# A change to a kernel

A Trainium2 kernel in raw Bass. Each change is traced through the code before it is run; then its result is given, and at the end why.

## The inputs

From the reference program:

~~~python
kernel_name = 'mk_decoder_postln_d1_seqx_r8_6158b8'
~~~

The reference program's inputs, by name, type and shape:

~~~text
x: float32 [32, 64, 128]
ctx_1024: float32 [32, 64, 128]
L0_attn_in_proj_w: float32 [384, 128]
L0_attn_in_proj_b: float32 [384]
L0_attn_out_proj_w: float32 [128, 128]
L0_attn_out_proj_b: float32 [128]
L0_xattn_Wq: float32 [128, 128]
L0_xattn_bq: float32 [128]
L0_xattn_Wk: float32 [128, 128]
L0_xattn_bk: float32 [128]
L0_xattn_Wv: float32 [128, 128]
L0_xattn_bv: float32 [128]
L0_xattn_Wo: float32 [128, 128]
L0_xattn_bo: float32 [128]
L0_ffn_sW1: float32 [1, 128, 512]
L0_ffn_sb1: float32 [1, 512]
L0_ffn_sW2: float32 [1, 512, 128]
L0_ffn_sb2: float32 [1, 128]
L0_ffn_rW1: float32 [15, 128, 256]
L0_ffn_rb1: float32 [15, 256]
L0_ffn_rW2: float32 [15, 256, 128]
L0_ffn_rb2: float32 [15, 128]
L0_ffn_gW: float32 [128, 15]
L0_ffn_gb: float32 [15]
~~~

## The kernel

This version passes the check below. Parts that the changes do not touch are left out, as marked.

~~~python
from contextlib import ExitStack
import concourse.bass as bass
from concourse import mybir
F32 = mybir.dt.float32
I32 = mybir.dt.int32
BF16 = mybir.dt.bfloat16
ALU = mybir.AluOpType
ACT = mybir.ActivationFunctionType
AX_X = mybir.AxisListType.X
P = 128
E = 128
S, B = 32, 64
T = S * B
NG = T // P
NC = 4
# ... lines 16 to 19 left out
EPS = 1e-5
# ... lines 21 to 32 left out
NE = 15
FE = 256
NX = NE + 2
TOPK = 3
EW = FE + 2 * E + 2
ROOM = T + P
NT = (TOPK * T + NE * (P - 1)) // P
TABLE = NT + -NT % 4
NL = NC + 2
RUNS = NL * NE
SOON = (NC - 1) * 4 * TOPK
NB = 8
NY = 4
# ... lines 46 to 52 left out
def build(nc, x_t, x_n, ctx_k, ctx_v, w_pack, c_pack, b_row, e_w, e_b2, g_w, g_b, k_row, out):
# ... lines 54 to 56 left out
    y_srt = nc.dram_tensor("y_srt", [NT * P, E], I32).ap()
    with ExitStack() as ctx:
        def sb(name, shape, dt=F32):
            return ctx.enter_context(nc.sbuf_tensor(name, shape, dt))
        def sem(name):
            return ctx.enter_context(nc.semaphore(name))
        psum = ctx.enter_context(nc.psum_tensor("psum", [P, 8 * 512], F32))
        bank = [psum[:, 512 * i:512 * i + 512] for i in range(8)]
# ... lines 65 to 80 left out
        probs = sb("probs", [P, 3, 512])
# ... lines 82 to 97 left out
        expert_w = sb("expert_w", [P, NX, EW])
# ... lines 99 to 104 left out
        ends = sb("ends", [P, NE], I32)
        gate_cols = sb("gate_cols", [P, NG, TOPK])
        route_in = sb("route_in", [P, 4, NE + 8])
        route_exp = sb("route_exp", [P, 4, NE + TOPK])
# ... lines 109 to 111 left out
        slot = sb("slot", [P, NG * TOPK], mybir.dt.uint32)
        totals = sb("totals", [P, NL, NE])
        more_sum = sb("more_sum", [P, NL + 1, NE])
        run_end = sb("run_end", [P, NL, NE])
# ... lines 116 to 118 left out
        t_data = sb("t_data", [P, 32], I32)
        late_f = sb("late_f", [1, LATE])
        used_f = sb("used_f", [1, NC + 1, TABLE // 2])
        done_at = sb("done_at", [1, NC + 1])
        half_most = sb("half_most", [1, 2])
        run_off = sb("run_off", [P, NL, NE])
        y_slot = sb("y_slot", [P, NG * TOPK], mybir.dt.uint32)
        t_late = sb("t_late", [1, LATE], I32)
        t_landed = sb("t_landed", [1, NC + 1, NY], I32)
# ... lines 128 to 137 left out
        mean_var3 = probs[:, 2, NG * 6:NG * 8].rearrange("p (g a) -> p g a", g=NG)
        rstd3 = probs[:, 2, NG * 8:NG * 9]
        nmean3 = probs[:, 2, NG * 9:NG * 10]
        var_eps3 = probs[:, 2, NG * 10:NG * 11]
        newton3 = probs[:, 2, NG * 11:NG * 12]
        selected = probs[:, 0, 0:4 * TOPK * NE].rearrange("p (a b) -> p a b", b=NE)
        gates = probs[:, 1, 0:NG * (NE + 1)].rearrange("p (g e) -> p g e", g=NG)
        ctx_room = expert_w[:, 0:6, 0:512]
# ... lines 146 to 153 left out
        o = NG * TOPK * P
# ... lines 155 to 158 left out
        one_hot = v_blocks_room[:, o:o + NG * TOPK * NE].rearrange("p (c n e) -> p c n e", c=NC, e=NE)
        o += NG * TOPK * NE
        mapped = v_blocks_room[:, o:o + 12 * 3 * NE].rearrange("p (n a e) -> p n a e", a=3, e=NE)
        o += 12 * 3 * NE
        moved = v_blocks_room[:, o:o + 36].rearrange("p (n a) -> p n a", a=3)
        o += 36
        y_map = v_blocks_room[:, o:o + NC * 3 * NE].rearrange("p (c a e) -> p c a e", a=3, e=NE)
# ... lines 166 to 174 left out
        x2T = ctxT_k[:, :, :, :].rearrange("p o a b -> p (o a b)")
        gatesT = ctx_kv_room[:, 3072:3072 + 2 * P].rearrange("p (a b) -> p a b", a=2)
        h_shared = [xT[:, :].rearrange("p (a b c) -> p a b c", a=2, b=2),
# ... lines 178 to 180 left out
        x_tile = k_heads_room[:, 0:NB * E].rearrange("p (a b) -> p a b", a=NB)
        o = NB * E
# ... lines 183 to 186 left out
        y_tile = k_heads_room[:, o:o + NB * E].rearrange("p (a b) -> p a b", a=NB)
# ... lines 188 to 239 left out
        s_routed = sem("s_routed")
# ... lines 241 to 250 left out
        s_landed = sem("s_landed")
        s_x_tile = [sem(f"s_x_tile{k}") for k in range(NB)]
# ... lines 253 to 257 left out
        s_tile_out = sem("s_tile_out")
        s_y_tile = sem("s_y_tile")
        s_y_stored = [sem(f"s_y_stored{k}") for k in range(NY)]
        s_y_got = [sem(f"s_y_got{c}") for c in range(NC - 1)]
# ... lines 262 to 267 stand in the diff
        s_nmean3 = sem("s_nmean3")
        s_gates = sem("s_gates")
        s_gates_turned = sem("s_gates_turned")
        s_gatesT = sem("s_gatesT")
        s_acc = sem("s_acc")
# ... lines 273 to 275 left out
        s_ln3 = sem("s_ln3")
# ... lines 277 to 315 left out
        SCALE1 = float(D) ** -0.5
        SCALE2 = float(E) ** -0.5
        CTX_EARLY = 5
        LAST_BANK = (7, 1, 2, 3)
# ... lines 320 to 326 stand in the diff
        def tile_weights(t):
            return stage[:, t % NS, :]
        def shared_bank(k, a):
            return bank[2 * (k % 2) + a]
# ... lines 331 to 334 left out
        def _(sp):
# ... lines 336 to 387 left out
            sp.dma_start(expert_w[:, :, :], e_w.rearrange("x p f -> p x f")).then_inc(s_expert_w, 16)
# ... lines 389 to 391 left out
            for e in range(0, NE, 4):
                k = min(4, NE - e)
                ends_of = nc.values_load_multi_w_load_instructions(
                    ends[0:1, e:e + k], engines=[SP], min_val=0, max_val=NE * ROOM - P,
                    skip_runtime_bounds_check_because="an expert has room for every token")[1]
                for j in range(k):
                    sp.dma_start(x_srt[bass.ds(ends_of[j], P), :], pad[:, :]).then_inc(s_filled, 16)
            late_rows = 16 * (1 + TOPK * NG - SOON)
            sp.wait_ge(s_late, 1)
            def rows_of(k):
                return sp.value_load(t_late[0:1, k:k + 1], min_val=16, max_val=late_rows)
            def x_row_of(t):
                return nc.values_load_multi_w_load_instructions(
                    tile_of(t, 0), engines=[SP], min_val=0, max_val=NE * ROOM,
                    skip_runtime_bounds_check_because="the table ends at the last tile's row")[1]
            def x_loaded(t, rows):
                if t < 4 * LATE:
                    if t % 4 == 0:
                        sp.wait_ge(s_late_rows, late_at)
# ... lines 411 to 422 stand in the diff
            sp.wait_ge(s_filled, 16 * (NE + 1))
            sp.wait_ge(s_scattered, 16 * (SOON - 1))
            for t in range(NB):
                if t == 4:
# ... lines 427 to 429 left out
            for t in range(NT):
                if t + NB < NT:
                    if t % 4 == 0:
                        if t + NB < 4 * LATE:
                            late_at = rows_of((t + NB) // 4)
# ... lines 435 to 442 stand in the diff
            sp.wait_ge(s_final_v, 1)
            store(sp, NC - 1, 3)
            sp.wait_ge(s_out, 16 * NC * PAIRS)
        @block.tensor
        def _(pe):
            pe.wait_ge(s_ones, 1)
            for _ in range(6):
                pe.matmul(bank[7][:, :], ones[:, :], ones[:, :].unsqueeze(1).broadcast_to([P, 4, P]), start=True, stop=True)
# ... lines 451 to 466 left out
            def proj_q(c):
# ... lines 468 to 470 left out
                first = P if c == 0 else 0
                pe.matmul(bank[0][:, first:512], weights[:, W_Q:W_Q + E], xT[:, 512 * c + first:512 * c + 512],
                          start=True, stop=True).then_inc(s_q_proj, 1)
            def proj_k(c):
# ... lines 475 to 477 left out
                first = P if c == 0 else 0
                pe.matmul(bank[1][:, first:512], weights[:, W_K:W_K + E], xT[:, 512 * c + first:512 * c + 512],
# ... lines 480 to 501 left out
            def subtract_max(g):
                pe.wait_ge(s_maxes, g + 1)
                pe.matmul(bank[2 + g % 2][:, :], neg_id[:, :], maxes[:, g % 2, :].unsqueeze(2).broadcast_to([P, 16, 32]),
# ... lines 505 to 589 left out
            def subtract_max2(p):
                pe.wait_ge(s_maxes2, p + 1)
                for k in range(2):
                    mm = pe.matmul(bank[2 * (p % 2) + k], neg_id[:, :], maxes2[:, p % 2, :].unsqueeze(1).unsqueeze(3).broadcast_to([P, 2, B, 4]),
# ... lines 594 to 639 left out
            def logits(c):
                bk = chain_bank(c, (s_logits_shifted, 2 * c + 1))
                for j in range(4):
                    g = 4 * c + j
                    mm = pe.matmul(bk[:, 16 * j:16 * j + NE], x2T[:, P * g:P * g + P], router_w[:, :], start=True, stop=True)
# ... lines 645 to 665 left out
            def shared_in(k):
# ... lines 667 to 671 left out
                if k >= 2:
                    pe.wait_ge(s_h_shared, 2 * (k - 1))
                for a in range(2):
                    pe.matmul(shared_bank(k, a), expert_w[:, NE + h, P * a:P * a + P], x2T[:, 512 * c:512 * c + 512],
# ... lines 676 to 684 stand in the diff
                    pe.wait_ge(s_h_shared, 4 * c + 4)
                    pe.wait_ge(s_gatesT, c // 2 + 1)
                    if c == 0:
                        pe.wait_ge(s_b2, 16)
                    if c == 1:
                        pe.wait_ge(s_acc, 1)
                    if c == 2:
                        pe.wait_ge(s_selected, NC - 1)
                    if c == NC - 1:
                        pe.wait_ge(s_ends, 2)
                        pe.wait_ge(s_landed, 1)
                    pe.matmul(bank[SHARED_BANK[c]][:, :], gatesT[:, c // 2, :], b2_blocks[:, c % 2, :], start=True, stop=False,
                              skip_group_check=True)
                o = bank[SHARED_BANK[c]][:, E * j:E * j + E]
                for k in range(2 * c, 2 * c + 2):
                    for a in range(2):
                        mm = pe.matmul(o, h_shared[c % 2][:, k % 2, a, P * j:P * j + P],
                                       expert_w[:, NE + k % 2, FE + E * a:FE + E * a + E], start=False,
                                       stop=(k % 2 == 1 and a == 1), skip_group_check=True)
                if j == 3:
                    mm.then_inc(s_shared_out, 1)
# ... lines 706 to 868 left out
            shared_out(0, 0)
            logits(3)
            shared_out(0, 1)
            shared_out(0, 2)
            ranks(3)
            shared_out(0, 3)
# ... lines 875 to 877 left out
            shared_out(1, 0)
            shared_out(1, 1)
            shared_out(1, 2)
            shared_out(1, 3)
            gates_turned(1)
            def tile_turned(t):
                pe.wait_ge(s_x_tile[t % NB], 16 * (t // NB + 1))
                if t >= 2:
                    pe.wait_ge(s_x_tileT, t - 1)
                pe.transpose(bank[t % 2][:, 0:P], x_tile[:, t % NB, :], ident).then_inc(s_tile_turned, 1)
# ... lines 888 to 896 left out
            def tile_out(t):
                pe.wait_ge(s_h_tile, t + 1)
                if t >= 2:
                    pe.wait_ge(s_y_tile, t - 1)
# ... lines 901 to 907 left out
            for i in range(NT + 2):
                if i < NT:
                    tile_turned(i)
                if 1 <= i < NT + 1:
                    tile_in(i - 1)
                if i == 2:
                    pe.wait_ge(s_acc, 2)
# ... lines 915 to 932 stand in the diff
            def q_masked(c):
                act.wait_ge(s_q_proj, c + 1)
                if c >= 2:
                    act.wait_ge(s_scores, 4 * (c - 1))
                first = 4 if c == 0 else 0
                for h in range(4):
                    a = act.activation(q_heads[:, c % 2, first:16, 32 * h:32 * h + 32],
                                       bank[0][:, :].rearrange("p (b s) -> p b s", s=S)[:, first:16, :], ACT.Identity,
# ... lines 941 to 971 left out
            def v_out(c):
                act.wait_ge(s_v_proj, c + 1)
                act.copy(v_rows[:, 4 * c:4 * c + 4, :].rearrange("p g e -> p (g e)"), bank[6 + c % 2][:, :]).then_inc(s_v_rows, 1)
            def x1T_by_octet(c):
                if c == NC - 1:
                    for j in range(4):
                        act.wait_ge(s_x1_turned, c + j + 1)
                        a = act.copy(x1T_out[:, c, :, j, :, :],
# ... lines 980 to 983 left out
                for n in range(2):
                    a = act.copy(x1T_out[:, c, n, :, :, :],
# ... lines 986 to 1024 left out
            def u2_out(p):
# ... lines 1026 to 1030 left out
                for b in range(2):
                    a = act.copy(dst[:, b, j, :, :, :],
                                 bank[6 + p % 2][:, 128 * b:128 * b + 128].rearrange("p (h j i) -> p h j i", h=2, j=16))
                a.then_inc(s_out_cols, 1)
            def x2T_out(c):
                act.wait_ge(s_x2_turned, c + 1)
                act.copy(x2T[:, 512 * c:512 * c + 512], bank[CHAIN_BANK[c]]).then_inc(s_x2T, 1)
# ... lines 1038 to 1045 left out
            def orT_out(c):
# ... lines 1047 to 1049 left out
                act.copy(o_rowsT[:, c % 2, :], bank[CHAIN_BANK[c]]).then_inc(s_o_rowsT, 1)
            def gates_out(h):
                act.wait_ge(s_gates_turned, h + 1)
                act.copy(gatesT[:, h, :], bank[7][:, P * h:P * h + P]).then_inc(s_gatesT, 1)
            def shared_gelu_late(n):
                k, a = 6 + n // 2, n % 2
# ... lines 1056 to 1062 stand in the diff
                    act.wait_ge(s_shared_psum, 2 * k + a + 1)
                    if k == 2 and a == 0:
                        act.wait_ge(s_out_rows, OCT)
                    if k >= 4 and a == 0:
                        act.wait_ge(s_shared_out, k // 2 - 1)
                    act.activation(h_shared[k // 2 % 2][:, k % 2, a, :], shared_bank(k, a), ACT.Gelu,
                                   bias=expert_w[:, NE + k % 2, EW - 2 + a:EW - 1 + a]).then_inc(s_h_shared, 1)
# ... lines 1070 to 1189 left out
            def applied3(first, count, half):
                act.wait_ge(s_nmean3, half)
                for g in range(first, first + count):
                    act.activation(acc[:, g, :], acc[:, g, :], ACT.Identity, bias=nmean3[:, g:g + 1],
                                   scale=rstd3[:, g:g + 1]).then_inc(s_final, 1)
            def root3(g0, g1, n):
                act.wait_ge(s_last_var, n)
                act.activation(rstd3[:, g0:g1], rstd3[:, g0:g1], ACT.Sqrt).then_inc(s_rstd3, 1)
            for i in range(NT + 1):
                if i < NT:
# ... lines 1200 to 1203 left out
                    for a in range(2):
                        ins = act.activation(h_tile[:, t % 2, a, :], bank[2 + t % 2][:, P * a:P * a + P], ACT.Gelu,
                                             bias=tile_weights(t)[:, EW - 2 + a:EW - 1 + a])
                    ins.then_inc(s_h_tile, 1)
                if i >= 1:
# ... lines 1209 to 1225 stand in the diff
            dve.memset(v_blocks[:, 0:B // 4, :].rearrange("p b e -> p (b e)"), 0.0).then_inc(s_v_zero, 1)
            dve.wait_ge(s_const, 16)
            dve.tensor_tensor(bias_q_masked[:, :], m_hg, bias_cols[:, 0:1].broadcast_to([P, 4]), ALU.mult)
            dve.tensor_tensor(bias_k_masked[:, :], m_h4, bias_cols[:, 1:2].broadcast_to([P, 4]), ALU.mult).then_inc(s_prep, 1)
            dve.memset(mean_var2[:, :, :, 2:3], EPS)
            dve.memset(more_sum[:, 0, :], 0.0)
# ... lines 1232 to 1234 left out
            dve.memset(run_data[:, 0, RUNS:RUNS + 1], float(NE * ROOM))
# ... lines 1236 to 1238 left out
            def k_masked_first():
                dve.wait_ge(s_prep, 2)
                dve.wait_ge(s_first_proj, 2)
                for h in range(4):
                    ins = dve.tensor_scalar(k_heads[:, 0, h, 0:P], bank[5][:, 0:P], m_h4[:, h:h + 1], bias_k_masked[:, h:h + 1],
                                            ALU.mult, ALU.add)
                ins.then_inc(s_k_start, 1)
                dve.wait_ge(s_k_proj, 1)
                for h in range(4):
                    ins = dve.tensor_scalar(k_heads[:, 0, h, P:512], bank[1][:, P:512], m_h4[:, h:h + 1],
                                            bias_k_masked[:, h:h + 1], ALU.mult, ALU.add)
                ins.then_inc(s_k_heads, 1)
            def ctx_out(i):
# ... lines 1252 to 1258 left out
                if h == 0:
                    dve.tensor_tensor(ctx_row[:, 0, :].rearrange("p (j h d) -> p j h d", j=16, h=4),
                                      bk.rearrange("p (h j d) -> p j h d", h=4, j=16),
                                      bias_rows[:, R_XK:R_XK + E].rearrange("p (j d) -> p j d", d=D).unsqueeze(2)
                                      .broadcast_to([P, 16, 4, D]), ALU.add).then_inc(s_ctx_row, 1)
                else:
                    dve.tensor_tensor(ctx_row[:, 1, :].rearrange("p (k d j) -> p k d j", k=2, d=D),
                                      bk.rearrange("p (k j d) -> p k d j", k=2, d=D),
                                      bias_rows[:, R_XV:R_XV + 2 * E].rearrange("p (j d) -> p d j", d=D).unsqueeze(1)
                                      .broadcast_to([P, 2, D, 32]), ALU.add).then_inc(s_ctx_row, 1)
# ... lines 1269 to 1315 left out
            def ln1_apply(c):
                dve.wait_ge(s_rstd1, 2 * (c + 1))
                for j in range(4):
                    dve.tensor_scalar(x1_pre[:, c % 2, j, :], x1_pre[:, c % 2, j, :], mean_var1[:, c % 2, j, 0:1],
                                      rstd1[:, c % 2, j:j + 1], ALU.subtract, ALU.mult).then_inc(s_x1, 1)
            def q_out(o):
# ... lines 1322 to 1324 left out
                dve.tensor_tensor(q_row.rearrange("p (j h d) -> p j h d", j=16, h=4),
                                  bank[4].rearrange("p (h j d) -> p j h d", h=4, j=16),
                                  bias_rows[:, R_XQ:R_XQ + E].rearrange("p (j d) -> p j d", d=D).unsqueeze(2)
                                  .broadcast_to([P, 16, 4, D]), ALU.add).then_inc(s_q_row, 1)
# ... lines 1329 to 1336 left out
            def q_masked_first(ms):
                dve.wait_ge(s_q_turned, 1)
                for h in range(2, 4):
                    ins = dve.tensor_scalar(q_heads2[:, 0, 64 * ms.start:64 * ms.stop, h].rearrange("p (m t) -> p m t", t=B),
                                            qT[:, 0, :].rearrange("p (t m) -> p m t", m=8)[:, ms, :], m_h4[:, h:h + 1],
                                            None, ALU.mult)
# ... lines 1343 to 1360 left out
            def head_sum(p):
# ... lines 1362 to 1367 left out
                elif p >= NORM_V + 2:
                    dve.wait_ge(s_probs2_v, p - 1 - NORM_V)
                dve.reciprocal(inv_sums2[:, p % 2, :], prob_sums2[:, p % 2, :]).then_inc(s_inv_sums2, 1)
            def normalise2_v(p):
                dve.wait_ge(s_inv_sums2, 2 * (p + 1))
                dve.tensor_tensor(probs2[:, p % 3, :].rearrange("p (t h) -> p t h", t=B),
                                  probs2[:, p % 3, :].rearrange("p (t h) -> p t h", t=B),
                                  inv_sums2[:, p % 2, :].unsqueeze(2).broadcast_to([P, B, 16]), ALU.mult).then_inc(s_probs2_v, 1)
# ... lines 1376 to 1392 left out
            def ln2_mean(c):
                dve.wait_ge(s_rstd2, c + 1)
                dve.scalar_tensor_tensor(out=nmean2[:, c % 2, :], in0=mean_var2[:, c % 2, :, 0], scalar=-1.0,
                                         in1=rstd2[:, c % 2, :], op0=ALU.mult, op1=ALU.mult).then_inc(s_nmean2, 1)
            step = [0]
            def routed(ins):
                step[0] += 1
                ins.then_inc(s_routed, 1)
                dve.wait_ge(s_routed, step[0])
            def route_top(c):
# ... lines 1403 to 1406 left out
                dve.tensor_tensor(route_in[:, :, 0:NE], bank[CHAIN_BANK[c]][:, 0:64].rearrange("p (g e) -> p g e", e=16)[:, :, 0:NE],
                                  router_b[:, :].unsqueeze(1).broadcast_to([P, 4, NE]), ALU.add).then_inc(s_logits_shifted, 1)
# ... lines 1409 to 1415 left out
                o4 = one_hot[:, c, :, :].rearrange("p (g k) e -> p g k e", k=TOPK)
                routed(dve.tensor_tensor(o4, row_consts[:, K_IOTA:K_IOTA + NE].unsqueeze(1).unsqueeze(1).broadcast_to([P, 4, TOPK, NE]),
                                         top_experts[:, :, 0:TOPK].unsqueeze(3).broadcast_to([P, 4, TOPK, NE]), ALU.is_equal))
# ... lines 1419 to 1423 left out
                dve.tensor_tensor(route_exp[:, :, :], route_in[:, :, 0:NE + TOPK],
                                  route_in[:, :, NE:NE + 1].broadcast_to([P, 4, NE + TOPK]), ALU.subtract).then_inc(s_logits_shifted, 1)
            def route_slots(c):
                dve.wait_ge(s_ranks, c + 1)
                dve.tensor_tensor(selected[:, :, :].rearrange("p (g k) e -> p g k e", k=TOPK), one_hot[:, c, :, :].rearrange("p (g k) e -> p g k e", k=TOPK),
                                  bank[CHAIN_BANK[c]][:, 0:64].rearrange("p (g e) -> p g e", e=16)[:, :, 0:NE]
                                  .unsqueeze(2).broadcast_to([P, 4, TOPK, NE]), ALU.mult).then_inc(s_selected, 1)
# ... lines 1431 to 1433 left out
            def route_gates(c):
# ... lines 1435 to 1441 left out
                dve.tensor_tensor(gates[:, 4 * c:4 * c + 4, 0:NE], route_in[:, :, 0:NE], chosen[:, 4 * c:4 * c + 4, :],
                                  ALU.mult).then_inc(s_gates, 1)
            def router_ready():
# ... lines 1445 to 1447 left out
                dve.tensor_scalar(carry[:, 0, :], row_consts[:, K_BASE:K_BASE + NE], 1.0 / P, None, ALU.mult).then_inc(s_router_ready, 1)
                dve.wait_ge(s_router_ready, 4)
            def shared_result(c):
                dve.wait_ge(s_shared_out, c + 1)
                dve.scalar_tensor_tensor(out=acc[:, 4 * c:4 * c + 4, :],
                                         in0=x2[:, 4 * c:4 * c + 4, :], scalar=2.0,
                                         in1=bank[SHARED_BANK[c]].rearrange("p (g e) -> p g e", e=E),
                                         op0=ALU.mult, op1=ALU.add).then_inc(s_acc, 1)
# ... lines 1456 to 1605 left out
            dve.tensor_tensor(totals[:, 2:NL, :], so_far, row_consts[:, K_BASE:K_BASE + NE].unsqueeze(1).broadcast_to([P, NC, NE]),
                              ALU.subtract).then_inc(s_ends, 1)
            shared_result(0)
# ... lines 1609 to 1611 left out
            by_expert = table_room.rearrange("p (c e j) -> p c e j", c=NL, j=NE)
            flat = totals[:, 2:NL, :].rearrange("p c e -> p (c e)")
            routed(dve.tensor_tensor(by_level, flat.unsqueeze(2).broadcast_to([P, NC * NE, NJ]),
                                     row_consts[:, K_J + 1:K_J + 1 + NJ].unsqueeze(1).broadcast_to([P, NC * NE, NJ]), ALU.is_gt))
            routed(dve.tensor_reduce(flat, by_level, AX_X, ALU.add))
            routed(dve.tensor_scalar(flat, flat, 1.0, None, ALU.add))
            for c in range(NL):
                ins = dve.tensor_tensor(by_expert[:, c, :, :], totals[:, c, :].unsqueeze(1).broadcast_to([P, NE, NE]),
                                        row_consts[:, K_L:K_FIRST].rearrange("p (e j) -> p e j", j=NE), ALU.mult)
            routed(ins)
            routed(dve.tensor_reduce(more_sum[:, 1:NL + 1, :], by_expert, AX_X, ALU.add))
            dve.tensor_scalar(late_f[:, :], row_consts[0:1, K_T + 3:K_T + 4 * LATE:4], more_sum[0:1, 1, NE - 1:NE],
                              float(16 * (TOPK * NG - SOON)), ALU.is_ge, ALU.mult)
            routed(dve.tensor_tensor(run_end[:, :, :], more_sum[:, 1:NL + 1, :], more_sum[:, 0:NL, :], ALU.subtract))
            dve.tensor_scalar(t_late[:, :], late_f[:, :], 16.0, None, ALU.add).then_inc(s_late, 1)
            routed(dve.tensor_tensor(run_end[:, :, :], run_end[:, :, :],
                                     more_sum[:, 0:NL, NE - 1:NE].broadcast_to([P, NL, NE]), ALU.add))
            dve.tensor_scalar(run_over[:, 1:RUNS + 1], run_end[:, :, :].rearrange("p c e -> p (c e)"), place, None, ALU.is_le)
            routed(dve.tensor_tensor(run_off[:, :, :], totals[:, :, :], run_end[:, :, :], ALU.subtract))
            routed(dve.scalar_tensor_tensor(out=run_data[:, 0, 0:RUNS].rearrange("p (c e) -> p c e", c=NL), in0=run_off[:, :, :],
                                            scalar=float(P), in1=row_consts[:, K_BASE:K_BASE + NE].unsqueeze(1)
                                            .broadcast_to([P, NL, NE]), op0=ALU.mult, op1=ALU.add))
            routed(dve.tensor_tensor(run_over[:, 0:RUNS + 1], run_over[:, 0:RUNS + 1], run_over[:, 1:RUNS + 2], ALU.subtract))
            run_here = table_room[:, 0:2 * RUNS + 2].rearrange("p (a r) -> p a r", a=2)
            routed(dve.tensor_tensor(run_here, run_data[:, :, :],
                                     run_over[:, 0:RUNS + 1].unsqueeze(1).broadcast_to([P, 2, RUNS + 1]), ALU.mult))
            routed(dve.tensor_reduce(tile_data[:, 0:2], run_here, AX_X, ALU.add))
            routed(dve.scalar_tensor_tensor(out=tile_data[:, 0:1], in0=place, scalar=float(P), in1=tile_data[:, 0:1],
                                            op0=ALU.mult, op1=ALU.add))
            routed(dve.tensor_scalar(tile_data[:, 0:1], tile_data[:, 0:1], float(NE * ROOM), None, ALU.min))
# ... lines 1642 to 1645 left out
            def expert_staged(t, expert_of):
                if t % 4 == 0:
                    expert_of = nc.values_load_multi_w_load_instructions(
                        tile_of(t, 1), engines=[mybir.EngineType.DVE], min_val=0, max_val=NE,
# ... lines 1650 to 1652 left out
                dve.tensor_copy(stage[:, t % NS, :],
                                expert_w[:, bass.ds(expert_of[t % 4], 1), :].rearrange("p a b -> p (a b)")).then_inc(s_staged, 1)
                return expert_of
            def xinT_out(t):
                dve.wait_ge(s_tile_turned, t + 1)
                if t >= 2:
                    dve.wait_ge(s_tile_psum, t - 1)
                dve.tensor_copy(x_tileT[:, t % 2, :], bank[t % 2][:, 0:P]).then_inc(s_x_tileT, 1)
# ... lines 1661 to 1675 stand in the diff
                elif n == 5:
                    routed(dve.tensor_scalar(used_f[:, :, :], used_f[:, :, :], 16.0, None, ALU.mult))
                elif n == 6:
                    with nc.allow_low_precision(reason="whole numbers below 2**24"):
                        dve.tensor_reduce(t_landed[0:1, :, :], used_f[:, :, :].rearrange("p c (j k) -> p c k j", k=NY),
                                          AX_X, ALU.add).then_inc(s_landed, 1)
            at = run_data[:, 0, 0:RUNS].rearrange("p (c e) -> p c e", c=NL)
            def y_map_first():
                dve.tensor_copy(y_map[:, 0, 2, :], row_consts[:, K_FIRST:K_FIRST + NE])
                routed(dve.tensor_tensor(y_map[:, 0, 0, :], at[:, 0, :], at[:, 1, :], ALU.subtract))
                routed(dve.tensor_tensor(y_map[:, 0, 0, :], y_map[:, 0, 0, :], totals[:, 0, :], ALU.mult))
                routed(dve.tensor_tensor(y_map[:, 0, 0, :], y_map[:, 0, 0, :], at[:, 1, :], ALU.add))
            def y_map_turns():
                dve.scalar_tensor_tensor(out=y_map[:, 1:NC, 2, :], in0=totals[:, 2:NL - 1, :], scalar=float(P),
                                         in1=row_consts[:, K_BASE:K_BASE + NE].unsqueeze(1).broadcast_to([P, NC - 1, NE]),
                                         op0=ALU.mult, op1=ALU.add)
                routed(dve.tensor_tensor(grew[:, 0:NC - 1, :], totals[:, 2:NL - 1, :], totals[:, 1:NL - 2, :], ALU.is_gt))
            def y_map_step(c):
                routed(dve.tensor_tensor(y_map[:, c, 1, :], at[:, c + 2, :], y_map[:, c, 0, :], ALU.subtract))
            def y_map_next(c):
                routed(dve.tensor_tensor(grew[:, c, :], grew[:, c, :], y_map[:, c, 1, :], ALU.mult))
# ... lines 1697 to 1708 stand in the diff
                elif n == 6:
                    routed(dve.tensor_tensor(moved[:, :, 0], moved[:, :, 0], moved[:, :, 1], ALU.add))
                elif n == 7:
                    dve.tensor_tensor(y_slot[:, cols], slot[:, cols], moved[:, :, 0], ALU.subtract).then_inc(s_y_slots, 1)
            def added(c, k):
                if k == 0:
                    dve.wait_ge(s_y_got[c], 16 * 4 * TOPK)
                    dve.wait_ge(s_acc, c + 1)
# ... lines 1717 to 1719 left out
                for g in range(4 * c, 4 * c + 4):
                    ins = dve.scalar_tensor_tensor(out=acc[:, g, :], in0=routed_y[k][:, g, :], scalar=gate_cols[:, g, k:k + 1],
                                                   in1=acc[:, g, :], op0=ALU.mult, op1=ALU.add)
                ins.then_inc(s_y_sum, 1)
            def last_added(g, k):
                routed(dve.scalar_tensor_tensor(out=acc[:, g, :], in0=routed_y[k][:, g, :], scalar=gate_cols[:, g, k:k + 1],
                                                in1=acc[:, g, :], op0=ALU.mult, op1=ALU.add))
            def last_stats(g):
                routed(dve.bn_stats(bn3[:, g, :], acc[:, g, :]))
# ... lines 1729 to 1735 stand in the diff
                dve.scalar_tensor_tensor(out=nmean3[:, gs], in0=mean_var3[:, gs, 0], scalar=-1.0,
                                         in1=rstd3[:, gs], op0=ALU.mult, op1=ALU.mult).then_inc(s_nmean3, 1)
            def sum_stats(c):
                dve.wait_ge(s_y_sum, 4 * c + TOPK)
# ... lines 1740 to 1742 left out
                dve.wait_ge(s_y_sum, 4 * c + TOPK + 1)
                for j in range(4):
                    ins = dve.bn_aggr(mean_var3[:, 4 * c + j, :], bn3[:, 4 * c + j, :])
                ins.then_inc(s_ln3, 1)
                dve.wait_ge(s_ln3, 2 * c + 1)
                dve.tensor_scalar(var_eps3[:, 4 * c:4 * c + 4], mean_var3[:, 4 * c:4 * c + 4, 1], EPS, None, ALU.add).then_inc(s_ln3, 1)
            def root_seed(c0, c1):
                gs = slice(4 * c0, 4 * c1)
                dve.wait_ge(s_ln3, 2 * c1)
                routed(dve.tensor_scalar(rstd3[:, gs].bitcast(I32), var_eps3[:, gs].bitcast(I32), 1, None, ALU.logical_shift_right))
                routed(dve.tensor_scalar(rstd3[:, gs].bitcast(I32), rstd3[:, gs].bitcast(I32), -1.0, float(0x5f3759df),
                                         ALU.mult, ALU.add))
            def newton_step(gs):
                routed(dve.scalar_tensor_tensor(out=newton3[:, gs], in0=var_eps3[:, gs], scalar=-0.5, in1=rstd3[:, gs],
                                                op0=ALU.mult, op1=ALU.mult))
                routed(dve.tensor_tensor(newton3[:, gs], newton3[:, gs], rstd3[:, gs], ALU.mult))
                routed(dve.scalar_tensor_tensor(out=rstd3[:, gs], in0=newton3[:, gs], scalar=1.5, in1=rstd3[:, gs],
                                                op0=ALU.add, op1=ALU.mult))
            def root_newton(c0, c1):
                newton_step(slice(4 * c0, 4 * c1))
            def sum_mean(c0, c1):
                gs = slice(4 * c0, 4 * c1)
                dve.scalar_tensor_tensor(out=nmean3[:, gs], in0=mean_var3[:, gs, 0], scalar=-1.0,
                                         in1=rstd3[:, gs], op0=ALU.mult, op1=ALU.mult).then_inc(s_nmean3, 1)
            def sum_applied(first, count, root):
                dve.wait_ge(s_nmean3, root)
                for g in range(first, first + count):
                    dve.tensor_scalar(acc[:, g, :], acc[:, g, :], rstd3[:, g:g + 1], nmean3[:, g:g + 1],
                                      ALU.mult, ALU.add).then_inc(s_final_v, 1)
            for t in range(NS):
                expert_of = expert_staged(t, expert_of)
            tiles_landed(0)
            y_map_first()
            shared_result(1)
# ... lines 1777 to 1788 stand in the diff
                if t in (11, 13, 15):
# ... lines 1790 to 1795 stand in the diff
                    if t == SUMS_AT[c] + 3:
                        sum_stats(c)
                if NS <= t + 2 < NT:
                    expert_of = expert_staged(t + 2, expert_of)
            root_seed(0, NC - 2)
# ... lines 1801 to 1827 stand in the diff
        @block.gpsimd
        def _(pool):
            pool.memset(v_blocks[:, B // 4:B, :].rearrange("p b e -> p (b e)"), 0.0).then_inc(s_v_zero, 1)
            pool.memset(minus_half[:, :], -0.5)
            def x_biased(c):
# ... lines 1833 to 1835 left out
                pool.tensor_tensor(x_rows[:, 4 * c:4 * c + 4, :], x_rows[:, 4 * c:4 * c + 4, :],
                                   bias_rows[:, R_BO:R_BO + E].unsqueeze(1).broadcast_to([P, 4, E]), ALU.add).then_inc(s_x_biased, 1)
            def normalise(g):
                pool.wait_ge(s_inv_sums, 2 * (g + 1))
                pool.tensor_tensor(probs[:, g % 3, :].rearrange("p (a t) -> p a t", t=S),
                                   probs[:, g % 3, :].rearrange("p (a t) -> p a t", t=S),
                                   inv_sums[:, g % 2, :].unsqueeze(2).broadcast_to([P, 16, S]), ALU.mult).then_inc(s_probs, 1)
            def rsqrt1(c):
                pool.wait_ge(s_ln1, 3 * (c + 1))
                pool.tensor_scalar(rstd1[:, c % 2, :], mean_var1[:, c % 2, :, 1], EPS, None, ALU.add).then_inc(s_rstd1, 1)
                pool.wait_ge(s_rstd1, 2 * (c + 1) - 1)
                pool.tensor_tensor(rstd1[:, c % 2, :], rstd1[:, c % 2, :], minus_half[:, :], ALU.pow).then_inc(s_rstd1, 1)
            def normalise2(p):
                pool.wait_ge(s_inv_sums2, 2 * (p + 1))
                pool.tensor_tensor(probs2[:, p % 3, :].rearrange("p (t h) -> p t h", t=B),
                                   probs2[:, p % 3, :].rearrange("p (t h) -> p t h", t=B),
                                   inv_sums2[:, p % 2, :].unsqueeze(2).broadcast_to([P, B, 16]), ALU.mult).then_inc(s_probs2, 1)
            def x1_biased(c):
                pool.wait_ge(s_x1_loaded[c], 32)
                pool.tensor_tensor(x1[:, 4 * c:4 * c + 4, :], x1[:, 4 * c:4 * c + 4, :],
                                   bias_rows[:, R_XO:R_XO + E].unsqueeze(1).broadcast_to([P, 4, E]), ALU.add).then_inc(s_x1_biased, 1)
# ... lines 1857 to 1859 left out
            def scatter(first, count):
                for n in range(first, first + count):
                    g, k = n // TOPK, n % TOPK
# ... lines 1863 to 1916 left out
            normalise2(13)
            scatter(8, 4)
            scatter(12, 3)
            rsqrt2(2)
# ... lines 1921 to 1929 stand in the diff
                if n < 4 * TOPK * (NC - 1):
                    got = s_y_got[g // 4]
                else:
                    got = s_y_last[g % 4] if g < NG - 1 else s_y_end[k]
                pool.indirect_dma_start(out=routed_y[k][:, g, :].bitcast(I32), out_offset=None, in_=y_srt,
                                        in_offset=bass.IndirectOffsetOnAxis(ap=y_slot[:, n:n + 1], axis=0)).then_inc(got, 16)
            def tiles_through(counts):
# ... lines 1937 to 1942 stand in the diff
            for n in range(2 * TOPK):
                gathered(n)
            tiles_through(first)
            for n in range(2 * TOPK, 4 * TOPK):
                gathered(n)
            for c in range(1, NC):
# ... lines 1949 to 1951 left out
                for n in range(4 * TOPK * c, 4 * TOPK * (c + 1)):
                    gathered(n)
            pool.wait_ge(s_scattered, 16 * (SOON - 1))
            pool.wait_ge(s_late_rows, 16 * (1 + TOPK * NG - SOON))
def layout(inputs):
# ... lines 1957 to 1995 left out
    a["k_row"] = np.concatenate([e, ROOM * e, t, P * t, P * np.arange(T // P),
                                 (e[None, :] <= e[:, None]).ravel(), ROOM * e + P, np.tile(e, NL), [NE]]).astype(np.float32)
# ... lines 1998 to 2010 left out
~~~

## The check

Each version is built for the chip and then run in the instruction-level simulator with its race detector on. The run must end, and the outputs must be finite and agree with the reference within bounds. A version can fail by a data race, a semaphore race, a deadlock, NaN or inf, wrong values, a read of memory that it has not written, or a refusal by the build. The simulator fills memory that was never written with NaN and refuses most reads of bytes that still belong to an earlier tile.

## Change 1, to the kernel above

~~~diff
--- before.py
+++ after.py
@@ -262,6 +262,8 @@
         s_y_sum = sem("s_y_sum")
         s_y_through = sem("s_y_through")
         s_y_slots = sem("s_y_slots")
+        s_y_map = sem("s_y_map")
+        s_y_moved = sem("s_y_moved")
         s_y_last = [sem(f"s_y_last{j}") for j in range(3)]
         s_y_end = [sem(f"s_y_end{k}") for k in range(TOPK)]
         s_last_var = sem("s_last_var")
@@ -320,7 +322,10 @@
         NORM_V = 14
         CHAIN_BANK = (5, 4, 5, 4)
         SUMS_AT = (47, 57)
-        Y_SLOTS_AT = (1, 16, 25, 34)
+        Y_SLOTS_AT = (8, 16, 25, 34)
+        SHARED_OUT_TILES = (46, 47, 48, 49)
+        SHARED_IN_TILES = (52, 53, 55, 56)
+        SHARED_TILES = (60, 61, 62, 63)
         SHARED_BANK = (6, 6, 5, 4)
         def tile_of(m, what):
             return t_data[m // 32 * 32 + what:m // 32 * 32 + what + 1, m % 32:m % 32 + 4]
@@ -411,12 +416,14 @@
                 elif t == 4 * LATE:
                     sp.wait_ge(s_late_rows, late_rows)
                 sp.dma_start(x_tile[:, t % NB, :], x_srt[bass.ds(rows[t % 4], P), :]).then_inc(s_x_tile[t % NB], 16)
-            def y_stored(p):
-                sp.wait_ge(s_y_tile, 2 * p + 2)
-                if p >= NY:
-                    sp.wait_ge(s_y_stored[p % NY], 16 * (p // NY))
-                sp.dma_start(y_srt[2 * P * p:2 * P * p + 2 * P, :].rearrange("(a p) e -> p a e", p=P),
-                             y_tile[:, 2 * p % NB:2 * p % NB + 2, :].bitcast(I32)).then_inc(s_y_stored[p % NY], 16)
+            def y_stored(n):
+                first, last = max(2 * n - 1, 0), min(2 * n, NT - 1)
+                sp.wait_ge(s_y_tile, last + 1)
+                if n >= NY:
+                    sp.wait_ge(s_y_stored[n % NY], 16 * (n // NY))
+                room = (first + 1) % NB
+                sp.dma_start(y_srt[P * first:P * last + P, :].rearrange("(a p) e -> p a e", p=P),
+                             y_tile[:, room:room + last + 1 - first, :].bitcast(I32)).then_inc(s_y_stored[n % NY], 16)
             late_at = rows_of(0)
             sp.wait_ge(s_tables, 1)
             x_rows_at = x_row_of(0)
@@ -435,8 +442,8 @@
                         x_rows_at = x_row_of(t + NB)
                     sp.wait_ge(s_tile_turned, t + 1)
                     x_loaded(t + NB, x_rows_at)
-                if t % 2 == 1:
-                    y_stored(t // 2)
+                if t % 2 == 0 or t == NT - 1:
+                    y_stored((t + 1) // 2)
             for g in range(NG - 1):
                 sp.wait_ge(s_final, g + 1)
                 store(sp, g // 4, g % 4)
@@ -676,9 +683,12 @@
                               start=True, stop=True).then_inc(s_shared_psum, 1)
             def shared_in_late(n):
                 k, a = 6 + n // 2, n % 2
+                if n == 0:
+                    pe.wait_ge(s_acc, NC - 1)
+                    pe.wait_ge(s_landed, 1)
                 if n >= 2:
                     pe.wait_ge(s_h_shared, 4 * (NC - 1) + n - 1)
-                pe.matmul(bank[a], expert_w[:, NE + k % 2, P * a:P * a + P], x2T[:, 512 * (NC - 1):512 * NC],
+                pe.matmul(bank[4 + a], expert_w[:, NE + k % 2, P * a:P * a + P], x2T[:, 512 * (NC - 1):512 * NC],
                           start=True, stop=True).then_inc(s_shared_psum, 1)
             def shared_out(c, j):
                 if j == 0:
@@ -915,18 +925,12 @@
                     pe.wait_ge(s_gatesT, 2)
                 if i >= 2:
                     tile_out(i - 2)
-            shared_in_late(0)
-            shared_in_late(1)
-            shared_out(2, 0)
-            shared_out(2, 1)
-            shared_out(2, 2)
-            shared_out(2, 3)
-            shared_in_late(2)
-            shared_in_late(3)
-            shared_out(3, 0)
-            shared_out(3, 1)
-            shared_out(3, 2)
-            shared_out(3, 3)
+                if i in SHARED_OUT_TILES:
+                    shared_out(2, SHARED_OUT_TILES.index(i))
+                if i in SHARED_IN_TILES:
+                    shared_in_late(SHARED_IN_TILES.index(i))
+                if i in SHARED_TILES:
+                    shared_out(3, SHARED_TILES.index(i))
         @block.scalar
         def _(act):
             act.dma_start(consts[:, :], c_pack).then_inc(s_const, 16)
@@ -1056,7 +1060,7 @@
                 act.wait_ge(s_shared_psum, 4 * (NC - 1) + n + 1)
                 if n == 0:
                     act.wait_ge(s_shared_out, NC - 2)
-                act.activation(h_shared[(NC - 1) % 2][:, k % 2, a, :], bank[a], ACT.Gelu,
+                act.activation(h_shared[(NC - 1) % 2][:, k % 2, a, :], bank[4 + a], ACT.Gelu,
                                bias=expert_w[:, NE + k % 2, EW - 2 + a:EW - 1 + a]).then_inc(s_h_shared, 1)
             def shared_gelu(k):
                 for a in range(2):
@@ -1209,17 +1213,16 @@
                     t = i - 1
                     act.wait_ge(s_tile_out, t + 1)
                     if t >= NB:
-                        act.wait_ge(s_y_stored[t // 2 % NY], 16 * (t // 2 // NY))
-                    act.copy(y_tile[:, t % NB, :], bank[6 + t % 2][:, 0:E]).then_inc(s_y_tile, 1)
-            shared_gelu_late(0)
-            shared_gelu_late(1)
-            shared_gelu_late(2)
-            shared_gelu_late(3)
+                        act.wait_ge(s_y_stored[(t + 1) // 2 % NY], 16 * ((t + 1) // 2 // NY))
+                    act.copy(y_tile[:, (t + 1) % NB, :], bank[6 + t % 2][:, 0:E]).then_inc(s_y_tile, 1)
+                if i - 1 in SHARED_IN_TILES:
+                    shared_gelu_late(SHARED_IN_TILES.index(i - 1))
             applied3(0, 4 * (NC - 2), 1)
+            root3(4 * (NC - 2), 4 * (NC - 1), 1)
             applied3(4 * (NC - 2), 4, 2)
-            root3(NG - 4, NG - 1, 1)
+            root3(NG - 4, NG - 1, 2)
             applied3(NG - 4, 3, 3)
-            root3(NG - 1, NG, 2)
+            root3(NG - 1, NG, 3)
         @block.vector
         def _(dve):
             dve.memset(ones[:, :], 1.0).then_inc(s_ones, 1)
@@ -1661,15 +1664,15 @@
             expert_of = None
             def tiles_landed(n):
                 if n == 0:
-                    dve.tensor_copy(done_at[:, 1:NC + 1], more_sum[0:1, NL + 1 - NC:NL + 1, NE - 1])
+                    dve.tensor_scalar(done_at[:, 1:NC + 1], more_sum[0:1, NL + 1 - NC:NL + 1, NE - 1], 1.0, None, ALU.add)
                     routed(dve.tensor_reduce(half_most[:, 0:1], count_bank[0:1, 64 + NC * NE:64 + (NC + 1) * NE], AX_X, ALU.max))
                 elif n == 1:
-                    routed(dve.tensor_scalar(half_most[:, 1:2], done_at[:, 1:2], float(-NE), None, ALU.add))
+                    routed(dve.tensor_scalar(half_most[:, 1:2], done_at[:, 1:2], float(-NE - 1), None, ALU.add))
                 elif n == 2:
                     routed(dve.scalar_tensor_tensor(out=half_most[:, 0:1], in0=half_most[:, 0:1], scalar=float(P),
                                                     in1=half_most[:, 1:2], op0=ALU.is_gt, op1=ALU.mult))
                 elif n == 3:
-                    routed(dve.tensor_scalar(done_at[:, 0:1], half_most[:, 0:1], float(NE), None, ALU.add))
+                    routed(dve.tensor_scalar(done_at[:, 0:1], half_most[:, 0:1], float(NE + 1), None, ALU.add))
                 elif n == 4:
                     routed(dve.tensor_tensor(used_f[:, :, :], row_consts[0:1, K_T:K_T + TABLE:2].unsqueeze(1).broadcast_to([1, NC + 1, TABLE // 2]),
                                              done_at[:, :].unsqueeze(2).broadcast_to([1, NC + 1, TABLE // 2]), ALU.is_lt))
@@ -1697,12 +1700,14 @@
                 routed(dve.tensor_tensor(y_map[:, c + 1, 0, :], y_map[:, c, 0, :], grew[:, c, :], ALU.add))
             def y_slots(c, n):
                 cols = slice(12 * c, 12 * c + 12)
-                if n == 0:
+                if n == 0 and c > 0:
                     routed(dve.tensor_tensor(mapped, one_hot[:, c, :, :].unsqueeze(2).broadcast_to([P, 12, 3, NE]),
                                              y_map[:, c, :, :].unsqueeze(1).broadcast_to([P, 12, 3, NE]), ALU.mult))
-                elif n == 2:
+                elif n == 2 and c > 0:
                     routed(dve.tensor_reduce(moved, mapped, AX_X, ALU.add))
                 elif n == 4:
+                    if c == 0:
+                        dve.wait_ge(s_y_moved, 7)
                     routed(dve.tensor_tensor(moved[:, :, 2], slot[:, cols], moved[:, :, 2], ALU.is_ge))
                 elif n == 5:
                     routed(dve.tensor_tensor(moved[:, :, 1], moved[:, :, 1], moved[:, :, 2], ALU.mult))
@@ -1729,7 +1734,10 @@
                 routed(dve.bn_aggr(mean_var3[:, g, :], bn3[:, g, :]))
             def last_root(g0, g1, n):
                 gs = slice(g0, g1)
-                routed(dve.tensor_scalar(var_eps3[:, gs], mean_var3[:, gs, 1], EPS, None, ALU.add))
+                if n == 1:
+                    dve.wait_ge(s_ln3, 2 * (NC - 1))
+                else:
+                    routed(dve.tensor_scalar(var_eps3[:, gs], mean_var3[:, gs, 1], EPS, None, ALU.add))
                 dve.reciprocal(rstd3[:, gs], var_eps3[:, gs]).then_inc(s_last_var, 1)
                 dve.wait_ge(s_rstd3, n)
                 newton_step(gs)
@@ -1777,12 +1785,13 @@
             for t in range(NT):
                 xinT_out(t)
                 if t == 0:
-                    y_map_step(0)
+                    dve.tensor_tensor(y_map[:, 0, 1, :], at[:, 2, :], y_map[:, 0, 0, :], ALU.subtract).then_inc(s_y_map, 1)
                 if t == 2:
                     tiles_landed(1)
                 if 4 <= t < 9:
                     tiles_landed(t - 2)
                 if t == 9:
+                    dve.wait_ge(s_y_map, 1)
                     y_map_turns()
                 if t in (10, 12, 14):
                     y_map_next((t - 10) // 2)
@@ -1790,6 +1799,8 @@
                     y_map_step((t - 9) // 2)
                 for c in range(NC):
                     y_slots(c, t - Y_SLOTS_AT[c])
+                if t == 51:
+                    shared_result(2)
                 for c in range(NC - 2):
                     if t - SUMS_AT[c] in (0, 1, 2):
                         added(c, t - SUMS_AT[c])
@@ -1801,27 +1812,23 @@
             for n in range(3):
                 root_newton(0, NC - 2)
             sum_mean(0, NC - 2)
-            shared_result(2)
             for k in range(TOPK):
                 added(NC - 2, k)
             sum_stats(NC - 2)
             shared_result(NC - 1)
-            root_seed(NC - 2, NC - 1)
-            for n in range(3):
-                root_newton(NC - 2, NC - 1)
-            sum_mean(NC - 2, NC - 1)
+            last_root(4 * (NC - 2), 4 * (NC - 1), 1)
             dve.wait_ge(s_acc, NC)
             for j in range(3):
                 dve.wait_ge(s_y_last[j], 16 * TOPK)
                 for k in range(TOPK):
                     last_added(NG - 4 + j, k)
                 last_stats(NG - 4 + j)
-            last_root(NG - 4, NG - 1, 1)
+            last_root(NG - 4, NG - 1, 2)
             for k in range(TOPK):
                 dve.wait_ge(s_y_end[k], 16)
                 last_added(NG - 1, k)
             last_stats(NG - 1)
-            last_root(NG - 1, NG, 2)
+            last_root(NG - 1, NG, 3)
             dve.wait_ge(s_nmean3, 4)
             dve.tensor_scalar(acc[:, NG - 1, :], acc[:, NG - 1, :], rstd3[:, NG - 1:NG], nmean3[:, NG - 1:NG],
                               ALU.mult, ALU.add).then_inc(s_final_v, 1)
@@ -1921,9 +1928,22 @@
             scatter(15, 3)
             rsqrt2(3)
             scatter(18, 30)
-            pool.wait_ge(s_landed, 1)
+            def y_slots_first():
+                pool.wait_ge(s_y_map, 1)
+                pool.tensor_tensor(mapped, one_hot[:, 0, :, :].unsqueeze(2).broadcast_to([P, 12, 3, NE]),
+                                   y_map[:, 0, :, :].unsqueeze(1).broadcast_to([P, 12, 3, NE]), ALU.mult).then_inc(s_y_moved, 1)
+                pool.wait_ge(s_y_moved, 1)
+                pool.tensor_tensor(mapped[:, :, :, 0:7], mapped[:, :, :, 0:7], mapped[:, :, :, 7:14], ALU.add).then_inc(s_y_moved, 1)
+                pool.wait_ge(s_y_moved, 2)
+                pool.tensor_tensor(mapped[:, :, :, 0:3], mapped[:, :, :, 0:3], mapped[:, :, :, 3:6], ALU.add).then_inc(s_y_moved, 1)
+                pool.tensor_tensor(mapped[:, :, :, 6], mapped[:, :, :, 6], mapped[:, :, :, 14], ALU.add).then_inc(s_y_moved, 1)
+                pool.wait_ge(s_y_moved, 4)
+                pool.tensor_tensor(mapped[:, :, :, 0], mapped[:, :, :, 0], mapped[:, :, :, 1], ALU.add).then_inc(s_y_moved, 1)
+                pool.tensor_tensor(mapped[:, :, :, 6], mapped[:, :, :, 6], mapped[:, :, :, 2], ALU.add).then_inc(s_y_moved, 1)
+                pool.wait_ge(s_y_moved, 6)
+                pool.tensor_tensor(moved, mapped[:, :, :, 0], mapped[:, :, :, 6], ALU.add).then_inc(s_y_moved, 1)
             def landed(i):
-                return [pool.value_load(t_landed[0:1, i, k:k + 1], min_val=16 * ((max(NE, 4 * TOPK * i) + 1) // 2 // NY),
+                return [pool.value_load(t_landed[0:1, i, k:k + 1], min_val=16 * ((max(NE, 4 * TOPK * i) // 2 + 1) // NY),
                                         max_val=16 * (TABLE // 2 // NY)) for k in range(NY)]
             def gathered(n):
                 g, k = n // TOPK, n % TOPK
@@ -1937,6 +1957,8 @@
                 for k in range(NY):
                     pool.wait_ge(s_y_stored[k], counts[k])
                 pool.sem_inc(s_y_through, 1)
+            y_slots_first()
+            pool.wait_ge(s_landed, 1)
             half, first = landed(0), landed(1)
             tiles_through(half)
             pool.wait_ge(s_y_slots, 1)
~~~

### Trace

1. Hunks in order.
   - Two new semaphores, `s_y_map` and `s_y_moved`.
   - `Y_SLOTS_AT[0]` goes from 1 to 8; three tuples of tile indices are added.
   - SP `y_stored(n)`: stores are regrouped as tile 0, then pairs 1-2, 3-4 and so on; this touches `y_tile`, `y_srt` and `s_y_stored`, and the SP loop condition changes.
   - PE `shared_in_late`: banks 0/1 become 4/5 with new waits on `s_acc` and `s_landed`. The shared work moves inside the tile loop.
   - ACT: the gelu reads banks 4/5, the `y_tile` slot becomes `(t+1)%NB`, the gelus move into the loop, and `root3` is called three times.
   - DVE: `tiles_landed` thresholds rise by 1; `y_slots` chunk 0 takes its sums from Pool; `last_root` gains n==1; `s_y_map` replaces a routed step; `shared_result(2)` moves to t==51; the tail changes.
   - Pool: `y_slots_first` is new and the `landed` minimum changes.

2. Constants. T=2048, NG=16, NT=(6144+1905)//128=62, TABLE=64. PE runs i=0..63, ACT i=0..62, DVE and SP t=0..61. Every entry of the three tuples is reached: PE's last is 63, and ACT's last is i-1=56.

3. Store grouping. n=0 gives first=last=0. n=1 gives 1..2, n=30 gives 59..60, and n=31 gives first=61, last=min(62,61)=61. The SP condition issues n=t/2 at even t and n=31 at t=61, so there are 32 stores, each tile once. The room is `(first+1)%NB`: n=0 uses slot 1; n=1 slots 2-3; n=3 (tiles 5,6) slots 6-7; n=4 (tiles 7,8) slots 0-1; n=31 slot 6. ACT writes tile t to `(t+1)%8`: tile 0 to 1, tile 7 to 0, tile 61 to 6. These match, and no pair wraps past slot 7.

4. Is slot reuse ordered? For t=8 (slot 1), ACT waits `s_y_stored[0] >= 16`, which is store 0. For t=9 (slot 2) it waits `s_y_stored[1] >= 16`, store 1. For t=61, n=31: it waits `s_y_stored[3] >= 112`, the seventh store there, n=27, tiles 53-54, and tile 53 held slot 6. Tile 7 takes slot 0, never used before, so it needs no wait. SP's wait `16*(n//NY)` lets only one store per semaphore be in flight, so a full multiple of 16 means landed, as the Trainium skill's page on DMA requires. SP at t=2 waits for y tile 2 after loading x through tile 10, so nothing blocks.

5. Do landed counts match the grouping? With D needed tiles, store n≥1 is needed when 2n-1<D, i.e. 2n<D+1; n=0 always is. `done_at` now holds D+1 and is compared with 0,2,4,... For the half entry, `half_most[1]` is (D1+1)-16 = D1-15, and the result adds NE+1=16, giving D1+1 or 16. Store count is D//2+1, and the least per semaphore is (D//2+1)//4, the new minimum. D=62 gives 32 stores, 128 per semaphore, equal to the maximum and to what SP delivers.

6. Pool sum tree. The product has 15 columns. 0-6 += 7-13; then 0-2 += 3-5 and 6 += 14; then 0 += 1 and 6 += 2; then `moved` = 0 + 6. All 15 enter once. Increments reach 1, 2, 4, 6, 7, with a wait at each of 1, 2, 4, 6; paired instructions touch disjoint columns. That meets the GPSIMD page's warning that consecutive Pool instructions are not a barrier between Q7 cores. Operands are SBUF with at most three free dims, and the one-hot sums are whole and exact.

7. Who wrote Pool's inputs, and who touches them later? `y_map[:,0,0]` and `[:,0,2]` come from `y_map_first`, whose last writes are routed; `[:,0,1]` is written at t=0 by the instruction that increments `s_y_map`; Pool waits `s_y_map >= 1`. DVE's `y_map_turns` and `y_map_step(1..3)` write rows 1-3 only. `y_map_next(0)` reads `[:,0,1]` at t=10, behind the `s_y_map` wait at t=9. `y_slots(0,4)` at t=12 waits `s_y_moved >= 7` before reading `moved`. DVE rewrites `mapped` at t=16 and `moved` at t=18, both after that wait; chunk 0 ends at t=15.

8. Does the t=12 wait deadlock? The last printed Pool lines before it are `normalise2(13)`, scatters and `rsqrt2`, and `y_slots_first` itself needs only t=0. The wait on `s_landed` (t=8) and the tile counts come after it, so there is no printed cycle. Lines 1863 to 1916 are left out.

9. `shared_out(2)` at i=46..49 fills bank 5 with one start at j=0. Tile banks are 0-1, 2-3 and 6-7, so nothing else clears bank 5. DVE at t=51 runs `shared_result(2)`, which needs `s_shared_out >= 3` from i=49. Earlier, t=47 waits for chunk 0's gathers: at most (1536+1905)//128=26 tiles, already stored by then.

10. `shared_in_late(0)` at i=52 waits `s_acc >= 3`, so bank 5's reader has finished before n=1 writes it at i=53. DVE's t=51 needs only PE's i=51 transpose, so no cycle. Bank 4 was read for counts in `tiles_landed(0)`; `s_landed` comes later on DVE, behind routed waits. The `s_ends` read precedes it too, and the routed chain over `totals` stands between.

11. Gelu interleave. ACT runs n=0 at i=53, n=1 at 54, n=2 at 56, n=3 at 57. PE n=2 at i=55 waits `s_h_shared >= 13`; ACT's i=53 needs `tile_out(52)`, issued at PE i=54. PE n=3 at i=56 waits 14; ACT's i=54 needs `tile_in(54)` and `tile_out(53)`, both at PE i=55, ahead of it. ACT n=3 needs psum from i=56. `s_shared_psum` is 12 before, so 13..16 fit. No cycle. `shared_out(3,0)` at i=60 waits 16, after every gelu read of bank 4, and its four parts end at i=63. `h_shared[1]` is rewritten only after `s_shared_out >= 2`.

12. Tail. `sum_stats(0..2)` run at t=50, t=60 and after the loop, bringing `s_ln3` to 6; `last_root(8,12,1)` waits 2*3=6, so `var_eps3` is complete. The reciprocals bring `s_last_var` to 1, 2, 3, ACT's roots bring `s_rstd3` to 1, 2, 3, and `s_nmean3` runs 1 (`sum_mean`), 2, 3, 4. ACT's order is applied 1, root 1, applied 2, root 2, applied 3, root 3, and DVE needs the roots in that order. Sqrt plus one Newton step replaces shift plus three, already the method for the last groups.

13. `shared_result(2)` now writes `acc[:, 8:12]` at t=51 instead of after the loop. Is another user in those bytes? The placement of `acc` is left out; groups 0-7 are already written before the loop. `added(2,0)` waits `s_acc >= 3`, which is met. The semaphore total cannot be formed; two more is small.

14. Forecast: every count traced agrees. The riskiest new access is the bank 5 write at i=53 in place of bank 1; `pe.wait_ge(s_acc, NC - 1)` closes it. Next is Pool's `moved`, closed by `dve.wait_ge(s_y_moved, 7)`. Remaining doubt lies in left-out aliasing of `acc`. A pass is expected.

Verdict before the run: it passes the check (chance of passing: 87 in 100).

### Result

The version passed the check. It also gave the right result on a Trainium2 chip.

## Why change 1 passed

A near version failed with a data race:

~~~text
RaceCondition: Single-core race (core 0)
WRITE(probs) without proper synchronization with prior op WRITE(probs) which is DVE instruction #629, but this WRITE is only synchronized with DVE instructions through #628.
Prior Instruction I-5587 : DVE TensorScalarPtr wait:S[s_ln3]>=5 out=[dt.float32@probs_set+1192:[[1536, 128], [1, 4]]] in=[dt.float32@probs_set+1137:[[1536, 128], [2, 4]], 0.00001] op0=AluOpType.add reverse0=False op1=AluOpType.bypass reverse1=False apply_transpose=False is_tensor_scalar_addr=False is_scalar_tensor_tensor=False is_tensor_tensor_scan=False negate_second_output=False  update:S[s_ln3]++1
[cut]
~~~

From that version to this one:

~~~diff
--- before.py
+++ after.py
@@ -1735,5 +1735,8 @@
             def last_root(g0, g1, n):
                 gs = slice(g0, g1)
-                routed(dve.tensor_scalar(var_eps3[:, gs], mean_var3[:, gs, 1], EPS, None, ALU.add))
+                if n == 1:
+                    dve.wait_ge(s_ln3, 2 * (NC - 1))
+                else:
+                    routed(dve.tensor_scalar(var_eps3[:, gs], mean_var3[:, gs, 1], EPS, None, ALU.add))
                 dve.reciprocal(rstd3[:, gs], var_eps3[:, gs]).then_inc(s_last_var, 1)
                 dve.wait_ge(s_rstd3, n)
~~~

`sum_stats(2)` writes `var_eps3` for groups 8 to 11 with `.then_inc(s_ln3, 1)` and no DVE wait on that increment after it. In the kernel before the change, `root_seed(NC - 2, NC - 1)` waited `dve.wait_ge(s_ln3, 2 * c1)`, which is 6, before touching those columns. The change replaces that call with `last_root(4 * (NC - 2), 4 * (NC - 1), 1)`, so the wait has to return there. It does: `dve.wait_ge(s_ln3, 2 * (NC - 1))`, also 6, from three `sum_stats` calls of two increments each, ahead of the reciprocal.

The near version instead ran `routed(dve.tensor_scalar(var_eps3...` for n=1 too. Its message names the prior write: offset 1192 = 1024 + 160 + 8, four elements, waiting `s_ln3` >= 5 (2*2+1) and adding 1. That is the last write of `sum_stats(2)`. The printed part of the message does not show the second write, but the `tensor_scalar` in `last_root` is the only printed write to those bytes after `sum_stats(2)`, and the repair skips it for n=1. That write was synchronized only through #628, while the prior one is #629.

The message shows the rule for DVE: a later write to the same bytes needs a wait or an explicit drain, even on one engine. The vector page supports the same caution for a read after a write, saying the DRAIN does not make it safe. A chip run of the near version: not run.

The trace in hindsight. Step 12 decided it: "waits 2*3=6, so `var_eps3` is complete" names the very wait the near version lacked, though step 14 ranked the bank 5 write as riskier.

One false step. Step 10: "DVE's t=51 needs only PE's i=51 transpose". The printed waits at t=51 also include `s_tile_psum` >= 50 and `s_shared_out` >= 3, the latter met at i=49, as step 9 says. The no-cycle finding stands.

Steps 8, 10 (the `s_ends` read of bank 4) and 13 (placement of `acc`) rested on left-out lines. The pass settles them for the simulator, and the chip's right result settles the values.

To carry over. When a call that began with a semaphore wait is replaced by a shared helper, check that the helper still waits for the earlier unwaited write on the same engine, and that it does not write those bytes again without that wait.
